# Attention sign mask on ScalarE and VectorE, half-split of the layer-0 value preparation, and retimed prepare and warm-up points

A Trainium2 kernel in raw Bass, reviewed for correctness before it was run.

## The reference

~~~python
import numpy as np
import jax
import jax.numpy as jnp
def _softmax(x, axis=-1):
    return jax.nn.softmax(x, axis=axis)
def _gelu(x):
    return jax.nn.gelu(x, approximate=True)
def _silu(x):
    return jax.nn.silu(x)
def _sigmoid(x):
    return jax.nn.sigmoid(x)
def _layernorm(x, axis=-1, eps=1e-05):
    m = jnp.mean(x, axis=axis, keepdims=True)
    v = jnp.var(x, axis=axis, keepdims=True)
    return (x - m) / jnp.sqrt(v + eps)
def _scatter_add(tgt, idx, src, axis=0):
    return tgt.at[idx].add(src)
def _segment_sum(src, seg, n):
    return jax.ops.segment_sum(src, seg, n)
kernel_name = 'mk_adj_preln_d4_adj_r2_cf9ea5'
def setup_inputs(seed: int=0):
    np.random.seed(seed)
    _w = jnp.asarray
    def _rec_inputs():
        import jax
        import jax.numpy as jnp
        _gk = jax.random.key(seed)
        x = -0.000929 + 1 * jax.random.normal(jax.random.fold_in(_gk, 1), (8, 2048, 64), jnp.float32)
        _a = jax.random.bernoulli(jax.random.fold_in(_gk, 2), 0.00195312, (8, 2048, 2048))
        _a = jnp.logical_or(_a, jnp.swapaxes(_a, -1, -2))
        _a = jnp.logical_or(_a, jnp.eye(2048, dtype=bool))
        _af = _a.astype(jnp.float32)
        _af = _af * jax.random.uniform(jax.random.fold_in(_gk, 3), (8, 2048, 2048), jnp.float32, 0.05, 1)
        adj = _af
        return (x, adj)
    x, adj = _rec_inputs()
    def _L0_gnn_setup():
        import jax, jax.numpy as jnp
        import numpy as np
        B, N, C, R = (4, 2048, 64, 16)
        EPS = 1e-12
        key = jax.random.key(seed)
        k_x, k_w, k_u = jax.random.split(key, 3)
        x = jax.random.normal(k_x, (B, N, C), dtype=jnp.float32)
        W = jax.random.uniform(k_w, (B, N, N), dtype=jnp.float32)
        U = 0.01 * jax.random.normal(k_u, (N, R), dtype=jnp.float32)
        w_scale = jnp.asarray(1.0, dtype=jnp.float32)
        return {'x': x, 'W': W, 'U': U, 'w_scale': w_scale}
    _L0_gnn_all = _L0_gnn_setup()
    _L0_gnn_in = {k: v for k, v in _L0_gnn_all.items() if k in ('U', 'w_scale')}
    del _L0_gnn_all
    def _L1_gnn_setup():
        import jax, jax.numpy as jnp
        import numpy as np
        ALPHA = 0.2
        NEG_INF = -9000000000000000.0
        key = jax.random.key(seed)
        k1, k2, k3, k4 = jax.random.split(key, 4)
        B, N, F_in, F_out = (32, 512, 64, 64)
        h = jax.random.normal(k1, (B, N, F_in), dtype=jnp.float32)
        adj = (jax.random.uniform(k2, (B, N, N)) < 0.05).astype(jnp.float32)
        adj = jnp.maximum(adj, jnp.eye(N, dtype=jnp.float32)[None])
        W = jax.random.normal(k3, (F_in, F_out), dtype=jnp.float32) * 0.1
        a = jax.random.normal(k4, (2 * F_out, 1), dtype=jnp.float32) * 0.1
        return {'h': h, 'adj': adj, 'W': W, 'a': a}
    _L1_gnn_all = _L1_gnn_setup()
    _L1_gnn_in = {k: v for k, v in _L1_gnn_all.items() if k in ('W', 'a')}
    del _L1_gnn_all
    def _L2_gnn_setup():
        import jax, jax.numpy as jnp
        import numpy as np
        B, N, H = (4, 2048, 64)
        key = jax.random.key(seed)
        ks = jax.random.split(key, 12)
        s = 1.0 / np.sqrt(H)
        h = jax.random.normal(ks[0], (B, N, H), dtype=jnp.float32)
        A = jax.random.uniform(ks[1], (B, N, N), dtype=jnp.float32)
        W1 = jax.random.normal(ks[2], (H, H), dtype=jnp.float32) * s
        b1 = jnp.zeros((H,), dtype=jnp.float32)
        W2 = jax.random.normal(ks[3], (H, H), dtype=jnp.float32) * s
        b2 = jnp.zeros((H,), dtype=jnp.float32)
        W_ih = jax.random.normal(ks[4], (3 * H, H), dtype=jnp.float32) * s
        b_ih = jnp.zeros((3 * H,), dtype=jnp.float32)
        W_hh = jax.random.normal(ks[5], (3 * H, H), dtype=jnp.float32) * s
        b_hh = jnp.zeros((3 * H,), dtype=jnp.float32)
        return {'h': h, 'A': A, 'W1': W1, 'b1': b1, 'W2': W2, 'b2': b2, 'W_ih': W_ih, 'b_ih': b_ih, 'W_hh': W_hh, 'b_hh': b_hh}
    _L2_gnn_all = _L2_gnn_setup()
    _L2_gnn_in = {k: v for k, v in _L2_gnn_all.items() if k in ('W1', 'b1', 'W2', 'b2', 'W_ih', 'b_ih', 'W_hh', 'b_hh')}
    del _L2_gnn_all
    def _L3_gnn_setup():
        import jax, jax.numpy as jnp
        import numpy as np
        B, L, C, OUT = (32, 512, 64, 64)
        BN_EPS = 1e-05
        key = jax.random.key(seed)
        kH, kA, kW = jax.random.split(key, 3)
        H = jax.random.normal(kH, (B, L, C), dtype=jnp.float32)
        A = jax.random.uniform(kA, (B, L, L), dtype=jnp.float32)
        gamma = jnp.ones((C,), jnp.float32)
        beta = jnp.zeros((C,), jnp.float32)
        W = jax.random.normal(kW, (C, OUT), dtype=jnp.float32) * 0.05
        b = jnp.zeros((OUT,), jnp.float32)
        return {'H': H, 'A': A, 'gamma': gamma, 'beta': beta, 'W': W, 'b': b}
    _L3_gnn_all = _L3_gnn_setup()
    _L3_gnn_in = {k: v for k, v in _L3_gnn_all.items() if k in ('gamma', 'beta', 'W', 'b')}
    del _L3_gnn_all
    return {'x': x, 'adj': adj, 'L0_gnn_U': _L0_gnn_in['U'], 'L0_gnn_w_scale': _L0_gnn_in['w_scale'], 'L1_gnn_W': _L1_gnn_in['W'], 'L1_gnn_a': _L1_gnn_in['a'], 'L2_gnn_W1': _L2_gnn_in['W1'], 'L2_gnn_b1': _L2_gnn_in['b1'], 'L2_gnn_W2': _L2_gnn_in['W2'], 'L2_gnn_b2': _L2_gnn_in['b2'], 'L2_gnn_W_ih': _L2_gnn_in['W_ih'], 'L2_gnn_b_ih': _L2_gnn_in['b_ih'], 'L2_gnn_W_hh': _L2_gnn_in['W_hh'], 'L2_gnn_b_hh': _L2_gnn_in['b_hh'], 'L3_gnn_gamma': _L3_gnn_in['gamma'], 'L3_gnn_beta': _L3_gnn_in['beta'], 'L3_gnn_W': _L3_gnn_in['W'], 'L3_gnn_b': _L3_gnn_in['b']}
def reference(x, adj, L0_gnn_U, L0_gnn_w_scale, L1_gnn_W, L1_gnn_a, L2_gnn_W1, L2_gnn_b1, L2_gnn_W2, L2_gnn_b2, L2_gnn_W_ih, L2_gnn_b_ih, L2_gnn_W_hh, L2_gnn_b_hh, L3_gnn_gamma, L3_gnn_beta, L3_gnn_W, L3_gnn_b):
    import jax
    import jax.numpy as jnp
    def _L0_gnn_ref(x, W, U, w_scale):
        import jax, jax.numpy as jnp
        import numpy as np
        B, N, C, R = (4, 2048, 64, 16)
        EPS = 1e-12
        Ws = 0.5 * (W + jnp.swapaxes(W, -1, -2))
        A = jax.nn.sigmoid(U @ U.T)
        K = Ws * A[None, :, :]
        deg = jnp.maximum(K.sum(axis=-1), EPS)
        d = jax.lax.rsqrt(deg)
        K = K * d[:, :, None] * d[:, None, :]
        return w_scale * jnp.einsum('bnm,bmc->bnc', K, x)
    def _L1_gnn_ref(h, adj, W, a):
        import jax, jax.numpy as jnp
        import numpy as np
        ALPHA = 0.2
        NEG_INF = -9000000000000000.0
        F_out = W.shape[1]
        Wh = jnp.matmul(h, W)
        a1, a2 = (a[:F_out, 0], a[F_out:, 0])
        s1 = Wh @ a1
        s2 = Wh @ a2
        e = s1[:, :, None] + s2[:, None, :]
        e = jnp.where(e > 0, e, ALPHA * e)
        attn_logits = jnp.where(adj > 0, e, NEG_INF)
        attention = jax.nn.softmax(attn_logits, axis=-1)
        h_out = jnp.matmul(attention, Wh)
        return jax.nn.elu(h_out)
    def _L2_gnn_ref(h, A, W1, b1, W2, b2, W_ih, b_ih, W_hh, b_hh):
        import jax, jax.numpy as jnp
        import numpy as np
        B, N, H = (4, 2048, 64)
        m = jax.nn.relu(jnp.einsum('bnh,hk->bnk', h, W1) + b1)
        m = jax.nn.relu(jnp.einsum('bnh,hk->bnk', m, W2) + b2)
        msg = jax.nn.relu(jnp.einsum('bij,bjh->bih', A, m))
        gi = jnp.einsum('bnh,gh->bng', msg, W_ih) + b_ih
        gh = jnp.einsum('bnh,gh->bng', h, W_hh) + b_hh
        i_r, i_z, i_n = jnp.split(gi, 3, axis=-1)
        h_r, h_z, h_n = jnp.split(gh, 3, axis=-1)
        r = jax.nn.sigmoid(i_r + h_r)
        z = jax.nn.sigmoid(i_z + h_z)
        n = jnp.tanh(i_n + r * h_n)
        return (1.0 - z) * n + z * h
    def _L3_gnn_ref(H, A, gamma, beta, W, b):
        import jax, jax.numpy as jnp
        import numpy as np
        B, L, C, OUT = (32, 512, 64, 64)
        BN_EPS = 1e-05
        batch, l, c = H.shape
        Hf = H.reshape(batch * l, c)
        mean = Hf.mean(axis=0)
        var = jnp.mean((Hf - mean) ** 2, axis=0)
        Hn = ((Hf - mean) * jax.lax.rsqrt(var + BN_EPS) * gamma + beta).reshape(batch, l, c)
        d = A.sum(axis=2)
        A_norm = jnp.sqrt(d)[:, :, None] * A * jax.lax.rsqrt(d)[:, None, :]
        A_hat = jnp.eye(l, dtype=A.dtype) - A_norm
        X = Hn @ W + b
        out = jnp.einsum('bij,bjo->bio', A_hat, X)
        return jax.nn.leaky_relu(out, negative_slope=0.01)
    h = jnp.maximum(_layernorm(x, axis=-1), 0.0)
    x = x + _L0_gnn_ref(h, adj, L0_gnn_U, L0_gnn_w_scale)
    h = jnp.maximum(_layernorm(x, axis=-1), 0.0)
    x = x + _L1_gnn_ref(h, adj, L1_gnn_W, L1_gnn_a)
    h = jnp.maximum(_layernorm(x, axis=-1), 0.0)
    x = x + _L2_gnn_ref(h, adj, L2_gnn_W1, L2_gnn_b1, L2_gnn_W2, L2_gnn_b2, L2_gnn_W_ih, L2_gnn_b_ih, L2_gnn_W_hh, L2_gnn_b_hh)
    h = jnp.maximum(_layernorm(x, axis=-1), 0.0)
    x = x + _L3_gnn_ref(h, adj, L3_gnn_gamma, L3_gnn_beta, L3_gnn_W, L3_gnn_b)
    return x
_drawn_inputs = setup_inputs
def setup_inputs(seed=0):
    import zlib
    import numpy as np
    out = dict(_drawn_inputs(seed))
    spreads = {'L2_gnn_b1': (0.0, 0.1),
     'L2_gnn_b2': (0.0, 0.1),
     'L2_gnn_b_ih': (0.0, 0.377),
     'L2_gnn_b_hh': (0.0, 0.559),
     'L3_gnn_gamma': (1.0, 0.2),
     'L3_gnn_beta': (0.0, 0.1),
     'L3_gnn_b': (0.0, 0.1)}
    factors = {'L0_gnn_U': 64.0}
    for name, (base, spread) in spreads.items():
        noise = np.random.default_rng([zlib.crc32(name.encode()), seed]).standard_normal(out[name].shape)
        drawn = base * np.exp(spread * noise) if base else spread * noise
        out[name] = jnp.asarray(drawn.astype(out[name].dtype))
    for name, factor in factors.items():
        out[name] = (out[name] * factor).astype(out[name].dtype)
    return out
~~~

## The kernel before

This version passed the check below.

Parts that the change does not touch are left out, as marked.

~~~python
from contextlib import ExitStack
import concourse.bass as bass
from concourse import mybir
ALU = mybir.AluOpType
ACT = mybir.ActivationFunctionType
AX = mybir.AxisListType.X
F32 = mybir.dt.float32
F16 = mybir.dt.float16
BF16 = mybir.dt.bfloat16
I32 = mybir.dt.int32
P = 128
CB = 4
MAT_SCALE = 1024.0
VEC_SCALE = 64.0
UNSCALE = 1.0 / (MAT_SCALE * VEC_SCALE)
ATT_SCALE = 1024.0
RING = 5
WARM = (68, 36, 10, 24)
FIN = 4
LEAD = 1
LATE = 3
STEEP = float(2 ** 40)
LN_EPS = 1e-5
BN_EPS = 1e-5
DEG_EPS = 1e-12
RSQRT_STEPS = 11
LN_STEPS = 6 + RSQRT_STEPS
U_SCALE = 16.0
W_SCALE = 256.0
class Chain:
    def __init__(self, eng, sem, base):
        self.eng, self.sem, self.base, self.n = eng, sem, base, 0
    def do(self, ins):
        ins.then_inc(self.sem, 1)
        self.n += 1
    def settle(self, back=0):
        self.eng.wait_ge(self.sem, self.base + (self.n - back))
    def link(self, ins):
        self.do(ins)
# ... lines 40 to 48 left out
def gnn_kernel(nc, x, adj, U, w_scale, L1W, L1a, W1, b1, W2, b2, W_ih, b_ih, W_hh, b_hh,
               gamma, beta, L3W, L3b, out, xs, vs):
    B, N, C = x.shape
    R = U.shape[1]
    NB = N // P
    NQ = NB // CB
    D = C + 1
    UK = 3 * R
    chunks = [(n, k) for n in range(NB) for k in range(n // CB + 1)]
    NCH = len(chunks)
    first_chunk = [chunks.index((n, 0)) for n in range(NB)]
    off_diag = [min(CB, n - CB * k) for n, k in chunks]
    up_index = [sum(1 for c in off_diag[:i] if c > 0) for i in range(NCH)]
    NUP = sum(1 for c in off_diag if c > 0)
    UPS = ((NUP + 1) // 2, NUP // 2)
    TCH = NB * NQ
# ... lines 65 to 69 left out
    with ctx:
        def sb(name, shape, dt):
            return ctx.enter_context(nc.sbuf_tensor(name, shape, dt))
        def sem(name):
            return ctx.enter_context(nc.semaphore(name))
        mat = sb("mat", [P, NB, NB, 2, P], F16)
        rows = sb("rows", [P, 2, N], F32)
        cols = sb("cols", [P, 2, NB, P], F32)
        s1row = cols[:, 0, :, :].rearrange("p i c -> p (i c)")
        m1T = s1row
        h_att = s1row[:, 0:NB * C].rearrange("p (i c) -> p i c", c=C)
        h_sq = s1row[:, NB * C:2 * NB * C].rearrange("p (i c) -> p i c", c=C)
        c16 = cols[:, 1, :, :].rearrange("p i c -> p (i c)").bitcast(F16)
        hs = c16[:, 0:NB * P].rearrange("p (i c) -> p i c", c=P)
        hT = c16[:, NB * P:2 * NB * P]
        u_nat = cols[:, 0, :, :].rearrange("p i c -> p (i c)").bitcast(F16)[:, 0:2 * NB * UK] \
            .rearrange("p (o i c) -> p o i c", o=2, i=NB)
        cat = sb("cat", [P, NB, 2 * C + 1], F32)
        h = cat[:, :, C:2 * C]
        h1 = cat[:, :, C:2 * C + 1]
        xt = sb("xt", [P, NB, C], F32)
        vec = sb("vec", [P, NB, 2 * D], F16)
        vec_d = sb("vec_d", [P, NB, 2 * D], F16)
        u_st = vec_d[:, :, :].rearrange("p i c -> p (i c)")[0:UK, 0:N]
        vout = vec_d[:, :, :].bitcast(F32)
        tmp = sb("tmp", [P, NB, D], F32)
        scr = sb("scr", [P, 6 * 512], F32)
        a_sum_b = scr[:, 0:1024].rearrange("p (s n) -> p s n", s=2)
        s_sig_b = scr[:, 1024:2048].rearrange("p (s n) -> p s n", s=2)
        k_f32_b = scr[:, 2048:3072].rearrange("p (s n) -> p s n", s=2)
        half = scr[:, :].bitcast(F16).rearrange("p (s n) -> p s n", n=512)
        pos_b, neg_b = half[:, 0:RING, :], half[:, RING:2 * RING, :]
        t_rz = scr[:, 0:512].rearrange("p (i c) -> p i c", i=CB)
        t_pre = scr[:, 512:768].rearrange("p (i c) -> p i c", i=CB)
        t_n = scr[:, 768:1024].rearrange("p (i c) -> p i c", i=CB)
        t_w = scr[:, 1024:1280].rearrange("p (i c) -> p i c", i=CB)
        msum = scr[:, 1280:1280 + CB * D].rearrange("p (i c) -> p i c", i=CB)
        catT = scr[:, 1600:1600 + CB * P]
        yred = sb("yred", [P, 2, 8 * D], F32)
        u_mv = yred[:, :, :].rearrange("p a c -> p (a c)").bitcast(F16)[0:UK, 0:N]
        nsum = yred[:, 0, :].rearrange("p (s c) -> p s c", c=D)
        nwt = yred[:, 1, :].rearrange("p (s c) -> p s c", c=D)
        yq = sb("yq", [P, CB, C], F32)
        rsum = sb("rsum", [P, NB, NQ], F32)
        st = sb("st", [P, 8, NB], F32)
        mean, var, deg, rstd, dinv, tn, dscale, sqd = (st[:, i, :] for i in range(8))
        var_deg, roots, root_tmp = (st[:, i:i + 2, :].rearrange("p t i -> p (t i)") for i in (1, 3, 5))
        coef = sb("coef", [P, 4, NB], F32)
        s2st = sb("s2st", [P, NB], F32)
        small = sb("small", [P, 4], F32)
        wsc = sb("wsc", [P, 1], F32)
        ident = sb("ident", [P, P], F32)
        ident16 = sb("ident16", [P, P], F16)
        zeros16 = sb("zeros16", [P, P], F16)
# ... lines 124 to 143 left out
        e_last = yred[0:1, 0, 2 * C:2 * C + D]
        a12 = scr[0:C, 0:2]
        g_rz = scr[:, 128:256]
        g_n = scr[:, 256:384]
        bih = scr[0:C, 384:384 + 3 * C]
        bhh = scr[0:C, 576:576 + 3 * C]
        bsum = scr[0:C, 768:1024]
        bhi = scr[0:C, 1024:1152].bitcast(F16)
        blo = scr[0:C, 1152:1280].bitcast(F16)
        waT = scr[0:C, 1280:1280 + P]
        wa = scr[:, 1408:1408 + C + 2]
        wa_s = scr[:, 1480:1480 + C + 2]
        w1s = scr[:, 1552:1552 + C]
        fold = yred[0:C, 0, 0:D]
        fmat = mat[:, :, :, :, :].rearrange("p j i s c -> p (j i s c)").bitcast(F32)
        fin_v = [fmat[:, t * NB * D:(t + 1) * NB * D].rearrange("p (i c) -> p i c", c=D) for t in range(FIN)]
        fin_x = [fmat[:, FIN * NB * D + t * NB * C:FIN * NB * D + (t + 1) * NB * C]
                 .rearrange("p (i c) -> p i c", c=C) for t in range(FIN)]
        fin_vt = [scr[:, 0:512], scr[:, 512:1024]]
        fin_r = [scr[:, 1024:1280], scr[:, 1280:1536]]
        fin_y = [scr[:, 1536:1792], scr[:, 1792:2048]]
        t_elu = scr[:, 2816:2816 + CB * C].rearrange("p (i c) -> p i c", c=C)
        tp = ctx.enter_context(nc.psum_tensor("tp", [P, 2, 512], F32))
        acc = [ctx.enter_context(nc.psum_tensor(f"acc{i}", [P, 3, 512], F32)) for i in range(2)]
# ... lines 168 to 192 left out
        kup_done = [sem(f"kup_done{i}") for i in range(2)]
        deg_done, deg_read, dh_done, v0_hi, v0_done, y_done, y_read, x1_done = (
            sem(n) for n in ("deg_done", "deg_read", "dh_done", "v0_hi", "v0_done", "y_done", "y_read", "x1_done"))
        ln0_step, h0_ready, deg_step, y_step, v_step, f_step = (
            sem(n) for n in ("ln0_step", "h0_ready", "deg_step", "y_step", "v_step", "f_step"))
        a2t_done, ahi_done, alo_done = (sem(n) for n in ("a2t_done", "ahi_done", "alo_done"))
        h_ready, ht_t, ht_cp, wh_mm, s1_mm, s1_cp, mx_in, mx_t, mx_r, mx_b = (sem(n) for n in (
            "h_ready", "ht_t", "ht_cp", "wh_mm", "s1_mm", "s1_cp", "mx_in", "mx_t", "mx_r", "mx_b"))
        nb_done, wh_read, hatt_ready, hs_hi, hs_lo, p_step = (sem(n) for n in (
            "nb_done", "wh_read", "hatt_ready", "hs_hi", "hs_lo", "p_step"))
        sq_done, v3_step = sem("sq_done"), sem("v3_step")
        coef_in, coef_done, bw_ready, bw_hi, b_ready, g1_done, g2_pool, g2_dve, pos_done, g_used = (sem(n) for n in (
            "coef_in", "coef_done", "bw_ready", "bw_hi", "b_ready", "g1_done", "g2_pool", "g2_dve", "pos_done", "g_used"))
        acc_done, acc_read, elu_in, elu_exp, m1_mm, m1_cp, m_mm, m_sum, v_hi, v_ready = (sem(n) for n in (
            "acc_done", "acc_read", "elu_in", "elu_exp", "m1_mm", "m1_cp", "m_mm", "m_sum", "v_hi", "v_ready"))
        msg_in, msg_done, cat_t, cat_cp, gate_mm, rz_done, pre_done, n_done, gru_done = (sem(n) for n in (
            "msg_in", "msg_done", "cat_t", "cat_cp", "gate_mm", "rz_done", "pre_done", "n_done", "gru_done"))
        x3_ready, m3_in, v3_done = sem("x3_ready"), sem("m3_in"), sem("v3_done")
        f_mm, f_vt, f_vtcp, f_out, f_relu, f_y, f_add = (sem(n) for n in (
            "f_mm", "f_vt", "f_vtcp", "f_out", "f_relu", "f_y", "f_add"))
        def known(b, k):
            return isinstance(b, int) and b * NCH + k <= 0
        def pool_g2(g):
            return g - g // 3
        POOL_G2 = pool_g2(TCH)
        PREP_AT = (8, 16, 24, 32, 38)
        HT_AT = 13
        block = ctx.enter_context(nc.Block())
        W_DMAS = 19
        SET_POOL, SET_IDENT, SET_WAT, SET_WA, SET_DVE = 10, 1, 16, 27, 29
        DEG_STEPS, V_STEPS = 3 + RSQRT_STEPS, 124
        F_SUMS, F_FOLD, F_ALL = 1, 21, 22
        @block.sync
        def _(sp):
            sp.dma_start(tmp[:, :, 0:R], U.rearrange("(i p) r -> p i r", p=P)).then_inc(w_in, 16)
            sp.dma_start(wsc[:, :], w_scale.partition_broadcast(P)).then_inc(w_in, 16)
            for o in (0, C):
                sp.dma_start(wa[o:o + C, 0:C], L1W).then_inc(w_in, 16)
                sp.dma_start(w1s[o:o + C, :], W1).then_inc(w_in, 16)
            for t in range(2):
                sp.dma_start(a12[:, t:t + 1], L1a[C * t:C * t + C, :]).then_inc(w_in, 16)
            sp.dma_start(w2s[:, :], W2).then_inc(w_in, 16)
            sp.dma_start(b1s[:, :], b1.rearrange("(c o) -> c o", o=1)).then_inc(w_in, 16)
            sp.dma_start(b2s[:, :], b2.partition_broadcast(P)).then_inc(w_in, 16)
            sp.dma_start(g_rz[:, 0:C], W_ih[0:2 * C, :]).then_inc(w_in, 16)
            sp.dma_start(g_rz[:, C:2 * C], W_hh[0:2 * C, :]).then_inc(w_in, 16)
            sp.wait_ge(set_pool, 1)
# ... lines 240 to 265 left out
            with sp.Fori(1, B) as b:
                for n in range(NB):
                    load_step(b, n, False)
                    if n == 1:
                        sp.wait_ge(v0_done, b)
                        sp.dma_start(h, xv[b]).then_inc(x0_in, 16)
                store_x1(b - 1)
# ... lines 273 to 325 left out
        USES = NB // 2
# ... lines 327 to 332 left out
        def _(pe):
# ... lines 334 to 395 left out
            def y_block(b, i, part=None):
                if part is not None and part > 0:
                    pass
                elif i == 0:
                    pe.wait_ge(v0_done, b + 1)
                    for o in range(2):
                        pe.wait_ge(kup_done[o], b * UPS[o] + UPS[o])
# ... lines 403 to 591 left out
            def final_transposed(t, c):
# ... lines 593 to 597 left out
                ins.then_inc(f_vt, 1)
            stay_warm(acc[0][:, 0, :], WARM[3])
            with pe.Fori(0, B // FIN) as t:
                final_transposed(t, 0)
# ... lines 602 to 613 left out
        def _(act):
            def k_sig(b, ck):
                w = (min(CB, chunks[ck][0] + 1 - CB * chunks[ck][1])) * P
                act.wait_ge(slog_done, b * NCH + (ck + 1))
                if not known(b, ck - 1):
                    act.wait_ge(kf_done, b * NCH + (ck - 1))
                act.activation(s_sig_b[:, ck % 2, 0:w], s_ps[:, ck % 2, 0:w], ACT.Sigmoid,
                               scale=1.0 / (U_SCALE * U_SCALE)).then_inc(sig_done, 1)
            def k_hi(b, ck):
                n, k = chunks[ck]
                m0, m1 = CB * k, min(CB * k + CB, n + 1)
                act.wait_ge(kf_done, b * NCH + (ck + 1))
                if not isinstance(b, int):
                    act.wait_ge(y_done, (b - 1) * NB + (n + 1))
                act.activation(mat[:, n, m0:m1, 0, :],
                               k_f32_b[:, ck % 2, 0:(m1 - m0) * P].rearrange("p (i c) -> p i c", c=P),
                               ACT.Copy).then_inc(khi_done, 1)
            def k_up(b, ck):
                n, k = chunks[ck]
                off, u = off_diag[ck], up_index[ck]
                if off <= 0 or u % 2 == 1:
                    return
                act.wait_ge(kup_t, b * NUP + (u + 1))
                act.activation(mat[:, CB * k:CB * k + off, n, :, :],
                               k_ps[u % 2][:, 0:off * 2 * P].rearrange("p (m s c) -> p m s c", s=2, c=P),
                               ACT.Copy).then_inc(kup_done[0], 1)
            def k_batch(b):
                for ck in range(NCH + LATE + 1):
                    if ck < NCH:
                        k_sig(b, ck)
                    if ck >= LATE + 1:
                        k_up(b, ck - LATE - 1)
                    if 1 <= ck <= NCH:
                        k_hi(b, ck - 1)
                act.wait_ge(dh_done, b + 1)
                act.activation(vec[:, :, 0:C], tmp[:, :, 0:C], ACT.Copy, scale=VEC_SCALE).then_inc(v0_hi, 1)
            k_batch(0)
            with act.Fori(1, B) as b:
                k_batch(b)
            def a_hi(b, c, wide):
                i, k = c // NQ, c % NQ
                act.wait_ge(a2t_done, b * TCH + (c + 1))
                act.activation(mat[:, CB * k:CB * k + CB, i, 0, :],
                               t_bank(c, wide).rearrange("p (j c) -> p j c", c=P), ACT.Copy,
                               scale=MAT_SCALE).then_inc(ahi_done, 1)
            for c in range(TCH):
                a_hi(0, c, False)
            def h_parts(b, layer, half):
                src, ready = (h_att, hatt_ready) if layer == 1 else (h, h_ready)
                act.wait_ge(ready, b * 2 + (half + 1))
                s = slice(8 * half, 8 * half + 8)
                act.activation(hs[:, s, 0:C], src[:, s, :], ACT.Copy).then_inc(hs_hi, 1)
            def h_copy(b, layer):
                for half in range(2):
                    act.wait_ge(ht_t, (b * 2 + (layer - 1)) * 2 + (half + 1))
                    act.activation(hT[:, half * 8 * P:(half + 1) * 8 * P], hT_ps[layer - 1][half], ACT.Copy).then_inc(ht_cp, 1)
            def layer1(b):
                for c in range(NQ):
                    act.wait_ge(s1_mm, b * NQ + (c + 1))
                    act.activation(s1row[:, c * 512:(c + 1) * 512], s1_ps[c], ACT.Copy,
                                   scale=1.0 / W_SCALE).then_inc(s1_cp, 1)
                act.wait_ge(coef_in, b + 1)
                act.activation(coef[:, :, :], coef[:, :, :], ACT.Exp, scale=1.0 / W_SCALE).then_inc(coef_done, 1)
                for half in range(2):
                    for t in range(2):
                        act.wait_ge(bw_ready, b * 4 + (2 * half + t + 1))
                        if half == 0 and t == 1:
                            act.wait_ge(v3_out, b * 16 + 16)
                        act.activation((vec, vec_d)[t][:, 8 * half:8 * half + 8, 0:D], tmp[:, 8 * t:8 * t + 8, :],
                                       ACT.Copy).then_inc(bw_hi, 1)
                for g in range(TCH):
                    q, j = g // NB, g % NB
                    if g >= RING:
                        act.wait_ge(g_used, b * TCH + (g - RING + 1))
                    act.activation(pos_b[:, g % RING, :], s1row[:, q * 512:(q + 1) * 512], ACT.Sigmoid,
                                   bias=s2st[:, j:j + 1], scale=STEEP).then_inc(pos_done, 1)
                    if q >= 1 and j == 5:
                        elu(b, q - 1)
                elu(b, NQ - 1)
            def elu(b, q):
                act.wait_ge(elu_in, b * NQ + (q + 1))
                act.activation(t_elu, t_elu, ACT.Exp).then_inc(elu_exp, 1)
            def layer2(b):
                for half in range(2):
                    h_parts(b, 2, half)
                h_copy(b, 2)
                for c in range(NQ):
                    act.wait_ge(m1_mm, b * NQ + (c + 1))
                    src = acc[0][0:C, c, :] if c < 2 else acc[1][0:C, 0, :] if c == 2 else tp[0:C, 0, :]
                    act.activation(m1T[0:C, c * 512:(c + 1) * 512], src, ACT.Relu, bias=b1s[:, 0:1],
                                   scale=1.0 / W_SCALE).then_inc(m1_cp, 1)
                for half in range(2):
                    s = slice(8 * half, 8 * half + 8)
                    act.wait_ge(m_sum, b * 2 + (half + 1))
                    act.activation(vec[:, s, 0:C], tmp[:, s, 0:C], ACT.Relu, scale=VEC_SCALE).then_inc(v_hi, 1)
                def gate_copies(q):
                    act.wait_ge(cat_t, b * NQ + (q + 1))
                    if q >= 1:
                        act.wait_ge(gate_mm, b * NQ + q)
                    act.activation(catT, tp[:, q % 2, :], ACT.Copy).then_inc(cat_cp, 1)
                    act.wait_ge(gate_mm, b * NQ + (q + 1))
                    if q >= 1:
                        act.wait_ge(gru_done, b * NQ + q)
                    for i in range(2):
                        ins = act.activation(t_rz[:, 2 * i:2 * i + 2, :], gate_ps[i][:, :, 0:2 * C], ACT.Tanh, scale=0.5)
                    ins.then_inc(rz_done, 1)
                def n_gate(q):
                    act.wait_ge(pre_done, b * NQ + (q + 1))
                    act.activation(t_n, t_pre, ACT.Tanh).then_inc(n_done, 1)
                for q in range(NQ):
                    if q >= 1:
                        gate_copies(q - 1)
                    act.wait_ge(msg_in, b * NQ + (q + 1))
                    act.activation(cat[:, CB * q:CB * q + CB, 0:C], msum[:, :, 0:C], ACT.Relu,
                                   scale=UNSCALE).then_inc(msg_done, 1)
                    if q >= 1:
                        n_gate(q - 1)
                gate_copies(NQ - 1)
                n_gate(NQ - 1)
            def layer3(b, follow):
                for half in range(2):
                    s = slice(8 * half, 8 * half + 8)
                    act.wait_ge(m3_in, b * 2 + (half + 1))
                    act.activation(vec[:, s, 0:D], tmp[:, s, :], ACT.Copy, scale=VEC_SCALE).then_inc(v_hi, 1)
                if follow:
                    for c in range(TCH):
                        a_hi(b + 1, c, True)
                        if c == PREP_AT[3] + 3:
                            for half in range(2):
                                h_parts(b + 1, 1, half)
# ... lines 744 to 755 left out
            def final_copy(t, c):
                act.wait_ge(f_vt, t * (FIN * NQ) + (c + 1))
                act.activation(fin_vt[c % 2][0:D, :], tp[0:D, c % 2, :], ACT.Copy).then_inc(f_vtcp, 1)
            with act.Fori(0, B // FIN) as t:
                final_copy(t, 0)
                for c in range(FIN * NQ):
# ... lines 762 to 764 left out
                    if c >= 2:
                        act.wait_ge(f_y, t * (FIN * NQ) + (c - 1))
                    act.activation(fin_r[c % 2], acc[c % 2][:, 0, 0:CB * C], ACT.Relu, scale=0.99).then_inc(f_relu, 1)
        @block.gpsimd
        def _(pool):
# ... lines 770 to 782 left out
            with pool.Fori(0, B) as b:
                for ck, (n, k) in enumerate(chunks):
                    m0, m1 = CB * k, min(CB * k + CB, n + 1)
                    pool.wait_ge(khi_done, b * NCH + (ck + 1))
                    pool.tensor_tensor(mat[:, n, m0:m1, 1, :],
                                       k_f32_b[:, ck % 2, 0:(m1 - m0) * P].rearrange("p (i c) -> p i c", c=P),
                                       mat[:, n, m0:m1, 0, :], ALU.subtract).then_inc(klo_done, 1)
            with pool.Fori(0, B) as b:
                for g in range(TCH):
                    if g % 3 < 2:
                        pool.wait_ge(g1_done, b * TCH + (g + 1))
                        pool.tensor_tensor(neg_b[:, g % RING, :], neg_b[:, g % RING, :], pos_b[:, g % RING, :],
                                           ALU.subtract).then_inc(g2_pool, 1)
                pool.wait_ge(x3_ready, b * 2 + 2)
                pool.tensor_tensor(h_sq, h, h, ALU.mult).then_inc(sq_done, 1)
# ... lines 798 to 808 left out
        def _(dve):
# ... lines 810 to 862 left out
            ch.link(dve.tensor_copy(w1_hi[:, :], w1s))
            ch.do(dve.tensor_tensor(w1_lo[:, :], w1s, w1_hi[:, :], ALU.subtract))
            ch.do(dve.tensor_copy(wa1_hi[:, :], wa_hi[:, C:C + 1].to_broadcast([P, P])))
            ch.link(dve.tensor_copy(wa1_lo[:, :], wa_lo[:, C:C + 1].to_broadcast([P, P])))
            assert ch.n == SET_WA, ch.n
            dve.wait_ge(set_pe, 3)
# ... lines 869 to 873 left out
            def k_sum(b, ck):
                n, k = chunks[ck]
                w = min(CB, n + 1 - CB * k) * P
                if k == 0:
                    row_landed(dve, b, n)
# ... lines 879 to 883 left out
            def k_mul(b, ck):
                n, k = chunks[ck]
                w = min(CB, n + 1 - CB * k) * P
                dve.wait_ge(sig_done, b * NCH + (ck + 1))
                dve.wait_ge(asum_done, b * NCH + (ck + 1))
# ... lines 889 to 902 left out
            def y_post(b, q):
# ... lines 904 to 909 left out
                dve.tensor_tensor(yq[:, :, :], yq[:, :, :],
                                  dscale[:, CB * q:CB * q + CB].unsqueeze(2).to_broadcast([P, CB, C]),
                                  ALU.mult).then_inc(y_step, 1)
                dve.wait_ge(y_step, b * NQ + (q + 1))
# ... lines 914 to 916 left out
            def k_batch(b, last):
# ... lines 918 to 929 left out
                        if n == 9:
                            dve.wait_ge(x0_in, b * 16 + 16)
                            centred(ln, h, h, (0, 8))
                        if n == 10:
                            centred(ln, h, h, (8, NB))
                        if n == 11:
                            rsqrt(ln, dve, rstd, var, tn)
                        if n == 12:
                            scaled(h, h0_ready, (0, 8))
                            scaled(h, h0_ready, (8, NB))
                assert ln.n == 6 + LN_STEPS, ln.n
                ch = Chain(dve, deg_step, b * DEG_STEPS)
                dve.wait_ge(kf_done, b * NCH + NCH)
                ch.link(dve.tensor_reduce(deg, rsum[:, :, :], AX, ALU.add))
                dve.wait_ge(deg_done, b + 1)
                dve.tensor_tensor(deg, deg, deg_ps, ALU.add).then_inc(deg_read, 1)
                dve.wait_ge(deg_read, b + 1)
                dve.wait_ge(h0_ready, b * 2 + 2)
                ch.link(dve.tensor_scalar(deg, deg, 1.0 / MAT_SCALE, DEG_EPS, ALU.mult, ALU.max))
                rsqrt(ch, dve, dinv, deg, tn)
                ch.do(dve.tensor_scalar(dscale, dinv, wsc[:, 0:1], UNSCALE, ALU.mult, ALU.mult))
                dve.tensor_tensor(tmp[:, :, 0:C], h, dinv.unsqueeze(2).to_broadcast([P, NB, C]),
                                  ALU.mult).then_inc(dh_done, 1)
                dve.wait_ge(v0_hi, b + 1)
                dve.scalar_tensor_tensor(out=vec[:, :, C:2 * C], in0=tmp[:, :, 0:C], scalar=VEC_SCALE,
                                         in1=vec[:, :, 0:C], op0=ALU.mult, op1=ALU.subtract).then_inc(v0_done, 1)
                assert ch.n == DEG_STEPS, ch.n
            k_batch(0, None)
            with dve.Fori(1, B) as b:
                k_batch(b, b - 1)
            def a_lo(b, c, wide):
                i, k = c // NQ, c % NQ
                dve.wait_ge(ahi_done, b * TCH + (c + 1))
                dve.scalar_tensor_tensor(out=mat[:, CB * k:CB * k + CB, i, 1, :],
                                         in0=t_bank(c, wide).rearrange("p (j c) -> p j c", c=P), scalar=MAT_SCALE,
                                         in1=mat[:, CB * k:CB * k + CB, i, 0, :], op0=ALU.mult,
                                         op1=ALU.subtract).then_inc(alo_done, 1)
            for c in range(TCH):
                if c % (NQ * CB) == NQ * (CB - 1):
                    y_post(B - 1, c // (NQ * CB))
                a_lo(0, c, False)
            def wide(v, q=None):
                if q is None:
                    return v.unsqueeze(2).to_broadcast([P, NB, C])
                return v[:, CB * q:CB * q + CB].unsqueeze(2).to_broadcast([P, CB, C])
            def low_part(b, layer, half):
                src = h_att if layer == 1 else h
                s = slice(8 * half, 8 * half + 8)
                dve.wait_ge(hs_hi, (b * 2 + (layer - 1)) * 2 + (half + 1))
                dve.tensor_tensor(hs[:, s, C:2 * C], src[:, s, :], hs[:, s, 0:C], ALU.subtract).then_inc(hs_lo, 1)
            def prepare(b, part, ch):
                if part == 0:
# ... lines 982 to 993 left out
            def layer1(b, ch):
# ... lines 995 to 1003 left out
                ch.link(dve.scalar_tensor_tensor(out=tn, in0=var, scalar=0.2, in1=var, op0=ALU.mult, op1=ALU.max))
                ch.do(dve.tensor_tensor(coef[:, 0, :], var, tn, ALU.subtract))
                ch.do(dve.scalar_tensor_tensor(out=coef[:, 1, :], in0=var, scalar=0.2, in1=tn, op0=ALU.mult,
                                               op1=ALU.subtract))
                ch.do(dve.tensor_scalar(coef[:, 2, :], s2, top, None, ALU.subtract))
                ch.do(dve.tensor_scalar(s2st[:, :], s2, STEEP / W_SCALE, None, ALU.mult))
                ch.settle(1)
# ... lines 1011 to 1013 left out
                for half in range(2):
                    s = slice(8 * half, 8 * half + 8)
                    for t in range(2):
                        w, part = coef[:, 2 + t, s], tmp[:, 8 * t:8 * t + 8, :]
                        if half == 1:
                            dve.wait_ge(b_ready, b * 2 + 1)
                        ins = dve.tensor_tensor(part[:, :, 0:C], wh_ps[:, s, :],
                                                w.unsqueeze(2).to_broadcast([P, 8, C]), ALU.mult)
                        if half == 1 and t == 1:
                            ins.then_inc(wh_read, 1)
                        dve.tensor_scalar(part[:, :, C:D], w.unsqueeze(2), W_SCALE, None, ALU.mult).then_inc(bw_ready, 1)
                    for t in range(2):
                        v = (vec, vec_d)[t]
                        dve.wait_ge(bw_hi, b * 4 + (2 * half + t + 1))
                        ins = dve.tensor_tensor(v[:, s, D:2 * D], tmp[:, 8 * t:8 * t + 8, :], v[:, s, 0:D], ALU.subtract)
                    ins.then_inc(b_ready, 1)
                dve.wait_ge(s1_cp, b * NQ + NQ)
                def neighbours(g):
                    q, j = g // NB, g % NB
                    if g >= RING:
                        dve.wait_ge(g_used, b * TCH + (g - RING + 1))
                    dve.tensor_scalar(neg_b[:, g % RING, :].rearrange("p (i c) -> p i c", c=P),
                                      mat[:, j, CB * q:CB * q + CB, 0, :], 0.0, None, ALU.is_gt).then_inc(nb_done, 1)
                def positive(g):
                    dve.wait_ge(nb_done, b * TCH + (g + 1))
                    dve.wait_ge(pos_done, b * TCH + (g + 1))
                    dve.tensor_tensor(pos_b[:, g % RING, :], neg_b[:, g % RING, :], pos_b[:, g % RING, :],
                                      ALU.mult).then_inc(g1_done, 1)
                def negative(g):
                    if g % 3 == 2:
                        dve.wait_ge(g1_done, b * TCH + (g + 1))
                        dve.tensor_tensor(neg_b[:, g % RING, :], neg_b[:, g % RING, :], pos_b[:, g % RING, :],
                                          ALU.subtract).then_inc(g2_dve, 1)
                def post(q):
                    a = acc[q % 2]
                    dve.wait_ge(acc_done, b * (3 * NQ) + (q + 1))
                    for bank in range(3):
                        k = min(3, 2 * CB - 3 * bank)
                        ins = dve.tensor_reduce(nsum[:, 3 * bank:3 * bank + k, :],
                                                a[:, bank, 0:k * 2 * D].rearrange("p (i s c) -> p i c s", s=2, c=D),
                                                AX, ALU.add)
                    ins.then_inc(acc_read, 1)
                    dve.wait_ge(acc_read, b * (3 * NQ) + (q + 1))
                    for t in range(2):
                        ch.do(dve.tensor_tensor(nwt[:, CB * t:CB * t + CB, :], nsum[:, CB * t:CB * t + CB, :],
                                                coef[:, t, CB * q:CB * q + CB].unsqueeze(2).to_broadcast([P, CB, D]),
                                                ALU.mult))
                    ch.settle()
                    ch.link(dve.tensor_tensor(nsum[:, 0:CB, :], nwt[:, 0:CB, :], nwt[:, CB:2 * CB, :], ALU.add))
                    den = tn[:, 0:CB]
                    ch.link(dve.reciprocal(den.unsqueeze(2), nsum[:, 0:CB, C:D]))
                    ch.link(dve.tensor_tensor(yq[:, :, :], nsum[:, 0:CB, 0:C],
                                              den.unsqueeze(2).to_broadcast([P, CB, C]), ALU.mult))
                    dve.tensor_scalar(t_elu, yq[:, :, :], 0.0, None, ALU.min).then_inc(elu_in, 1)
                    return q
                def post_end(q):
# ... lines 1070 to 1089 left out
            def values(b, ch, half):
                s = slice(8 * half, 8 * half + 8)
                ch.do(dve.tensor_tensor(tmp[:, s, 0:C], h[:, s, :], dinv[:, s].unsqueeze(2).to_broadcast([P, 8, C]),
                                        ALU.mult))
                dve.tensor_copy(tmp[:, s, C:D], dinv[:, s].unsqueeze(2)).then_inc(m3_in, 1)
            def layer2(b, ch):
                centred(ch, xt, h, (8, NB))
# ... lines 1097 to 1099 left out
                for half in range(2):
                    low_part(b, 2, half)
                ch.do(dve.memset(vec[:, :, C:D], VEC_SCALE))
                ch.do(dve.memset(vec[:, :, 2 * D - 1:2 * D], 0.0))
                for half in range(2):
                    s = slice(8 * half, 8 * half + 8)
                    dve.wait_ge(m_mm, b * 2 + (half + 1))
                    dve.tensor_tensor(tmp[:, s, 0:C], m_ps[:, s, :], b2s[:, :].unsqueeze(1).to_broadcast([P, 8, C]),
                                      ALU.add).then_inc(m_sum, 1)
                for half in range(2):
                    s = slice(8 * half, 8 * half + 8)
                    dve.wait_ge(v_hi, b * 4 + (half + 1))
                    ch.link(dve.tensor_scalar(tmp[:, s, 0:C], tmp[:, s, 0:C], 0.0, VEC_SCALE, ALU.max, ALU.mult))
                    dve.tensor_tensor(vec[:, s, D:D + C], tmp[:, s, 0:C], vec[:, s, 0:C],
                                      ALU.subtract).then_inc(v_ready, 1)
                def message(q):
                    dve.wait_ge(acc_done, b * (3 * NQ) + NQ + (q + 1))
# ... lines 1117 to 1123 left out
                    dve.wait_ge(acc_read, b * (3 * NQ) + NQ + (q + 1))
                    dve.tensor_scalar(deg[:, CB * q:CB * q + CB].unsqueeze(2), msum[:, :, C:D], UNSCALE, None,
                                      ALU.mult).then_inc(msg_in, 1)
                def gru(q):
                    dve.wait_ge(rz_done, b * NQ + (q + 1))
                    for k in range(2):
                        s = slice(2 * k, 2 * k + 2)
                        ch.do(dve.scalar_tensor_tensor(out=t_w[:, s, :], in0=t_rz[:, s, 0:C], scalar=1.0,
                                                       in1=gate_ps[k][:, :, 3 * C:4 * C], op0=ALU.add, op1=ALU.mult))
# ... lines 1133 to 1162 left out
            def layer3(b, ch, follow):
                def values_low(half):
                    s = slice(8 * half, 8 * half + 8)
                    dve.wait_ge(v_hi, b * 4 + 2 + (half + 1))
                    dve.scalar_tensor_tensor(out=vec[:, s, D:2 * D], in0=tmp[:, s, :], scalar=VEC_SCALE,
                                             in1=vec[:, s, 0:D], op0=ALU.mult, op1=ALU.subtract).then_inc(v_ready, 1)
                layer_norm(ch, xt, h, x3_ready, (8, NB))
                dve.wait_ge(x3_ready, b * 2 + 2)
# ... lines 1171 to 1243 left out
_INS = ['x', 'adj', 'L0_gnn_U', 'L0_gnn_w_scale', 'L1_gnn_W', 'L1_gnn_a', 'L2_gnn_W1', 'L2_gnn_b1', 'L2_gnn_W2',
        'L2_gnn_b2', 'L2_gnn_W_ih', 'L2_gnn_b_ih', 'L2_gnn_W_hh', 'L2_gnn_b_hh', 'L3_gnn_gamma', 'L3_gnn_beta',
        'L3_gnn_W', 'L3_gnn_b']
def kernel(**inputs):
# ... lines 1248 to 1253 left out
    for name in _INS:
        a = _np.ascontiguousarray(inputs[name])
        arrays[f"in_{name}_dram"] = a
        args.append(nc.dram_tensor(f"in_{name}_dram", a.shape, _mybir.dt.from_np(a.dtype), kind="ExternalInput").ap())
    b, n, c = inputs["x"].shape
    out = nc.dram_tensor("out_0_dram", (b, n, c), _mybir.dt.float32, kind="ExternalOutput").ap()
    xs = nc.dram_tensor("x_scratch", (b, P, n // P, c), _mybir.dt.float32, kind="Internal").ap()
    vs = nc.dram_tensor("v_scratch", (b, P, n // P, c + 1), _mybir.dt.float32, kind="Internal").ap()
# ... lines 1262 to 1265 left out
~~~

## The change

The layer-1 score sign no longer comes from a steep Sigmoid. ScalarE writes a steep Relu in bfloat16, and VectorE takes the minimum of that and the 0/1 neighbour mask, which again gives a 0/1 positive mask in float16. The layer-0 scaled values now go through ScalarE and VectorE in two halves of eight blocks, so the high-part copy of one half overlaps the low-part work of the other. The next batch's layer norm is prepared a few transpose chunks earlier, and the counts of warm-up matmuls are retuned.

~~~diff
--- before.py
+++ after.py
@@ -14,9 +14,9 @@
 VEC_SCALE = 64.0
 UNSCALE = 1.0 / (MAT_SCALE * VEC_SCALE)
 ATT_SCALE = 1024.0
 RING = 5
-WARM = (68, 36, 10, 24)
+WARM = (68, 48, 10, 12)
 FIN = 4
 LEAD = 1
 LATE = 3
 STEEP = float(2 ** 40)
@@ -98,8 +98,9 @@
         s_sig_b = scr[:, 1024:2048].rearrange("p (s n) -> p s n", s=2)
         k_f32_b = scr[:, 2048:3072].rearrange("p (s n) -> p s n", s=2)
         half = scr[:, :].bitcast(F16).rearrange("p (s n) -> p s n", n=512)
         pos_b, neg_b = half[:, 0:RING, :], half[:, RING:2 * RING, :]
+        large_b = scr[:, :].bitcast(BF16).rearrange("p (s n) -> p s n", n=512)[:, 0:RING, :]
         t_rz = scr[:, 0:512].rearrange("p (i c) -> p i c", i=CB)
         t_pre = scr[:, 512:768].rearrange("p (i c) -> p i c", i=CB)
         t_n = scr[:, 768:1024].rearrange("p (i c) -> p i c", i=CB)
         t_w = scr[:, 1024:1280].rearrange("p (i c) -> p i c", i=CB)
@@ -214,9 +215,9 @@
             return isinstance(b, int) and b * NCH + k <= 0
         def pool_g2(g):
             return g - g // 3
         POOL_G2 = pool_g2(TCH)
-        PREP_AT = (8, 16, 24, 32, 38)
+        PREP_AT = (6, 12, 20, 28, 34)
         HT_AT = 13
         block = ctx.enter_context(nc.Block())
         W_DMAS = 19
         SET_POOL, SET_IDENT, SET_WAT, SET_WA, SET_DVE = 10, 1, 16, 27, 29
@@ -644,10 +645,12 @@
                     if ck >= LATE + 1:
                         k_up(b, ck - LATE - 1)
                     if 1 <= ck <= NCH:
                         k_hi(b, ck - 1)
-                act.wait_ge(dh_done, b + 1)
-                act.activation(vec[:, :, 0:C], tmp[:, :, 0:C], ACT.Copy, scale=VEC_SCALE).then_inc(v0_hi, 1)
+                for half in range(2):
+                    s = slice(8 * half, 8 * half + 8)
+                    act.wait_ge(dh_done, b * 2 + (half + 1))
+                    act.activation(vec[:, s, 0:C], tmp[:, s, 0:C], ACT.Copy, scale=VEC_SCALE).then_inc(v0_hi, 1)
             k_batch(0)
             with act.Fori(1, B) as b:
                 k_batch(b)
             def a_hi(b, c, wide):
@@ -684,9 +687,9 @@
                 for g in range(TCH):
                     q, j = g // NB, g % NB
                     if g >= RING:
                         act.wait_ge(g_used, b * TCH + (g - RING + 1))
-                    act.activation(pos_b[:, g % RING, :], s1row[:, q * 512:(q + 1) * 512], ACT.Sigmoid,
+                    act.activation(large_b[:, g % RING, :], s1row[:, q * 512:(q + 1) * 512], ACT.Relu,
                                    bias=s2st[:, j:j + 1], scale=STEEP).then_inc(pos_done, 1)
                     if q >= 1 and j == 5:
                         elu(b, q - 1)
                 elu(b, NQ - 1)
@@ -947,13 +950,17 @@
                 dve.wait_ge(h0_ready, b * 2 + 2)
                 ch.link(dve.tensor_scalar(deg, deg, 1.0 / MAT_SCALE, DEG_EPS, ALU.mult, ALU.max))
                 rsqrt(ch, dve, dinv, deg, tn)
                 ch.do(dve.tensor_scalar(dscale, dinv, wsc[:, 0:1], UNSCALE, ALU.mult, ALU.mult))
-                dve.tensor_tensor(tmp[:, :, 0:C], h, dinv.unsqueeze(2).to_broadcast([P, NB, C]),
-                                  ALU.mult).then_inc(dh_done, 1)
-                dve.wait_ge(v0_hi, b + 1)
-                dve.scalar_tensor_tensor(out=vec[:, :, C:2 * C], in0=tmp[:, :, 0:C], scalar=VEC_SCALE,
-                                         in1=vec[:, :, 0:C], op0=ALU.mult, op1=ALU.subtract).then_inc(v0_done, 1)
+                for s in (slice(0, 8), slice(8, NB)):
+                    dve.tensor_tensor(tmp[:, s, 0:C], h[:, s, :], dinv[:, s].unsqueeze(2).to_broadcast([P, 8, C]),
+                                      ALU.mult).then_inc(dh_done, 1)
+                for half in range(2):
+                    s = slice(8 * half, 8 * half + 8)
+                    dve.wait_ge(v0_hi, b * 2 + (half + 1))
+                    ins = dve.scalar_tensor_tensor(out=vec[:, s, C:2 * C], in0=tmp[:, s, 0:C], scalar=VEC_SCALE,
+                                                   in1=vec[:, s, 0:C], op0=ALU.mult, op1=ALU.subtract)
+                ins.then_inc(v0_done, 1)
                 assert ch.n == DEG_STEPS, ch.n
             k_batch(0, None)
             with dve.Fori(1, B) as b:
                 k_batch(b, b - 1)
@@ -1036,10 +1043,10 @@
                                       mat[:, j, CB * q:CB * q + CB, 0, :], 0.0, None, ALU.is_gt).then_inc(nb_done, 1)
                 def positive(g):
                     dve.wait_ge(nb_done, b * TCH + (g + 1))
                     dve.wait_ge(pos_done, b * TCH + (g + 1))
-                    dve.tensor_tensor(pos_b[:, g % RING, :], neg_b[:, g % RING, :], pos_b[:, g % RING, :],
-                                      ALU.mult).then_inc(g1_done, 1)
+                    dve.tensor_tensor(pos_b[:, g % RING, :], neg_b[:, g % RING, :], large_b[:, g % RING, :],
+                                      ALU.min).then_inc(g1_done, 1)
                 def negative(g):
                     if g % 3 == 2:
                         dve.wait_ge(g1_done, b * TCH + (g + 1))
                         dve.tensor_tensor(neg_b[:, g % RING, :], neg_b[:, g % RING, :], pos_b[:, g % RING, :],
~~~

## The check

The check is the build for the chip, then a run in the instruction-level simulator with its race detector on. The run must end, and the outputs must be finite and agree with the reference within bounds. The ways it can end:

A. it passes
B. a data race: two accesses to the same memory (SBUF, PSUM or DRAM) that nothing orders, a PSUM bank conflict among them
C. a semaphore race: a wait that different increments can meet, or an increment or clear that is not ordered with a wait and can change what the wait sees
D. deadlock or hang: instructions wait on each other for ever, whether the build finds the cycle, the simulator stops, or the run times out
E. NaN or inf turns up in an output or on the way
F. wrong values: finite, but they differ from the reference by more than the check allows
G. a read of memory that was never written or still holds another tile's data, or an access out of bounds
H. the build refuses the kernel: no space, an operand or instruction that the hardware rules do not allow, or a check of the builder such as low-precision accumulation
I. the chip stops the program with an error

## The review, before the run

**Sign mask, values.** `s1row` holds s1, because the copy out of PSUM uses `scale=1.0 / W_SCALE`. `s2st` is `s2 * STEEP / W_SCALE`. The activation therefore forms 2^40·(s1+s2), as it did before.

Relu gives 0 for negative sums. For a positive sum of 0.01 it gives about 1e10, and for a sum of 10 about 1e13. Those would overflow float16, but the output view is `bitcast(BF16)`, whose range holds them.

`ALU.min` against a mask of exactly 0 or 1 yields 0 or 1, unless 0 < s1+s2 < 2^-40. Leaky ReLU is continuous there, so such a pair costs nothing. No infinity or NaN arises, and the float16 output is exact.

**Sign mask, memory.** `large_b` is slots 0 to 4 of 512 two-byte elements in `scr`, byte for byte the same as `pos_b`. `neg_b` starts at slot 5, and `t_elu` at float32 column 2816 lies beyond both.

The minimum is in place, with equal element size and identical addresses. ScalarE refills a slot only after `act.wait_ge(g_used, b * TCH + (g - RING + 1))`. VectorE reads after `pos_done`, and GpSimd reads after `g1_done`. None of these counts changed.

Mixed input dtypes already occur in this kernel, as in `w1_lo` from float32 and float16. Relu with a bias pointer and a scale is already used in `layer2`.

**Half-split counts.** `dh_done` now rises by 2 per batch, and ScalarE waits for `b * 2 + (half + 1)`. `v0_hi` also rises by 2, and VectorE waits for the same form. At b=7 the waits are 15 and 16, and the totals end at 16.

`v0_done` still rises once per batch, on the second low-part instruction. The visible waits, `sp.wait_ge(v0_done, b)` and `pe.wait_ge(v0_done, b + 1)`, stay correct. Putting the increment on the last of several in-order VectorE instructions matches the existing `b_ready` pattern.

**Half-split hazards.** Both `dh_done` instructions are issued before the first `v0_hi` wait, so no cycle forms. While VectorE writes `tmp[:, 8:16]`, ScalarE reads `tmp[:, 0:8]`. While VectorE writes `vec[:, 0:8, C:2 * C]`, ScalarE writes `vec[:, 8:16, 0:C]`. Both pairs are disjoint.

The same-engine read of `tmp` is ordered through ScalarE by `dh_done` and `v0_hi`. Old `vec` contents are protected because `k_hi` has already waited for all of the previous batch's `y_done`. None of the split instructions goes through `ch`, so the `DEG_STEPS` assertion holds. The slices have eight blocks each, matching `to_broadcast([P, 8, C])`.

**Prepare points.** This is the least certain place, because `prepare` and the layer-3 loop are only partly visible. ScalarE runs `h_parts` at `PREP_AT[3] + 3`, now 31. That sits between part 3 at 28 and part 4 at 34, the same +3 and +3 spacing as 32, 35 and 38. So `hatt_ready` is produced before ScalarE blocks, and `hs_hi` before `low_part` needs it.

Part 0 at c=6 needs the next `xt`. If VectorE stalls there, `a_lo(5)` is done. Even two transpose banks let TensorE finish c=7, which frees row 1. The sync queue could then reach the row-3 load, so a hang needs the `xt` load to sit later than that.

Points 12 and 28 may coincide with a layer-3 post if that loop uses the visible `y_post` cadence. That would matter only if the two are mutually exclusive branches or share live scratch. `h_att` overlays `m1T`, whose readers VectorE has already waited for through `m_mm`. It does not overlap `h_sq`. `hs` was last read in layer 2.

**Warm-up counts.** 36→48 and 24→12 change the number of `stay_warm` dummy matmuls. No visible semaphore count depends on them.

The remaining doubts are a hidden wait on `dh_done` or `v0_hi`, or an order that depended on the old prepare points. No visible line supports either.

Chances: A 79%, B 5%, C 1%, D 6%, E 1%, F 4%, G 1%, H 2%, I 1%.

Forecast: A

## The result

The version passed the check.

## An earlier try

An earlier version of this change produced NaN or inf:

~~~text
NonfiniteError: scr has 48647 nonfinite elements, 74.22943115234375%
~~~

From that version to this one:

~~~diff
--- before.py
+++ after.py
@@ -93,18 +93,19 @@
         u_st = vec_d[:, :, :].rearrange("p i c -> p (i c)")[0:UK, 0:N]
         vout = vec_d[:, :, :].bitcast(F32)
         tmp = sb("tmp", [P, NB, D], F32)
         scr = sb("scr", [P, 6 * 512], F32)
         a_sum_b = scr[:, 0:1024].rearrange("p (s n) -> p s n", s=2)
         s_sig_b = scr[:, 1024:2048].rearrange("p (s n) -> p s n", s=2)
         k_f32_b = scr[:, 2048:3072].rearrange("p (s n) -> p s n", s=2)
         half = scr[:, :].bitcast(F16).rearrange("p (s n) -> p s n", n=512)
         pos_b, neg_b = half[:, 0:RING, :], half[:, RING:2 * RING, :]
+        large_b = scr[:, :].bitcast(BF16).rearrange("p (s n) -> p s n", n=512)[:, 0:RING, :]
         t_rz = scr[:, 0:512].rearrange("p (i c) -> p i c", i=CB)
         t_pre = scr[:, 512:768].rearrange("p (i c) -> p i c", i=CB)
         t_n = scr[:, 768:1024].rearrange("p (i c) -> p i c", i=CB)
         t_w = scr[:, 1024:1280].rearrange("p (i c) -> p i c", i=CB)
         msum = scr[:, 1280:1280 + CB * D].rearrange("p (i c) -> p i c", i=CB)
         catT = scr[:, 1600:1600 + CB * P]
         yred = sb("yred", [P, 2, 8 * D], F32)
         u_mv = yred[:, :, :].rearrange("p a c -> p (a c)").bitcast(F16)[0:UK, 0:N]
         nsum = yred[:, 0, :].rearrange("p (s c) -> p s c", c=D)
@@ -681,19 +682,19 @@
                         act.wait_ge(bw_ready, b * 4 + (2 * half + t + 1))
                         if half == 0 and t == 1:
                             act.wait_ge(v3_out, b * 16 + 16)
                         act.activation((vec, vec_d)[t][:, 8 * half:8 * half + 8, 0:D], tmp[:, 8 * t:8 * t + 8, :],
                                        ACT.Copy).then_inc(bw_hi, 1)
                 for g in range(TCH):
                     q, j = g // NB, g % NB
                     if g >= RING:
                         act.wait_ge(g_used, b * TCH + (g - RING + 1))
-                    act.activation(pos_b[:, g % RING, :], s1row[:, q * 512:(q + 1) * 512], ACT.Relu,
+                    act.activation(large_b[:, g % RING, :], s1row[:, q * 512:(q + 1) * 512], ACT.Relu,
                                    bias=s2st[:, j:j + 1], scale=STEEP).then_inc(pos_done, 1)
                     if q >= 1 and j == 5:
                         elu(b, q - 1)
                 elu(b, NQ - 1)
             def elu(b, q):
                 act.wait_ge(elu_in, b * NQ + (q + 1))
                 act.activation(t_elu, t_elu, ACT.Exp).then_inc(elu_exp, 1)
             def layer2(b):
                 for half in range(2):
@@ -1037,19 +1038,19 @@
                 def neighbours(g):
                     q, j = g // NB, g % NB
                     if g >= RING:
                         dve.wait_ge(g_used, b * TCH + (g - RING + 1))
                     dve.tensor_scalar(neg_b[:, g % RING, :].rearrange("p (i c) -> p i c", c=P),
                                       mat[:, j, CB * q:CB * q + CB, 0, :], 0.0, None, ALU.is_gt).then_inc(nb_done, 1)
                 def positive(g):
                     dve.wait_ge(nb_done, b * TCH + (g + 1))
                     dve.wait_ge(pos_done, b * TCH + (g + 1))
-                    dve.tensor_tensor(pos_b[:, g % RING, :], neg_b[:, g % RING, :], pos_b[:, g % RING, :],
+                    dve.tensor_tensor(pos_b[:, g % RING, :], neg_b[:, g % RING, :], large_b[:, g % RING, :],
                                       ALU.min).then_inc(g1_done, 1)
                 def negative(g):
                     if g % 3 == 2:
                         dve.wait_ge(g1_done, b * TCH + (g + 1))
                         dve.tensor_tensor(neg_b[:, g % RING, :], neg_b[:, g % RING, :], pos_b[:, g % RING, :],
                                           ALU.subtract).then_inc(g2_dve, 1)
                 def post(q):
                     a = acc[q % 2]
                     dve.wait_ge(acc_done, b * (3 * NQ) + (q + 1))
~~~

## Which parts matter

Each of these was run through the same check:

- the change without its part at lines 18 to 18 (from `WARM = (68, 36, 10, 24)`) of the kernel before: passed the check
- the change without its part at lines 648 to 649 (from `act.wait_ge(dh_done, b + 1)`) of the kernel before: failed with a data race ("RaceCondition: Single-core race (core 0) / READ(tmp) without proper synchronization with prior op WRITE(tmp) which is DVE instruction #169, but this READ is only synchronized with DVE instructions through #168. / Prior Instruction I-11375 : DVE TensorTensor out=[dt.float32@tmp_set+520:[[1040, 128], [65, 8], [1, 64]]] in=[dt.float32@cat_set+1096:[[2064, 128], [129, 8], [1, 64]], dt.float32@st_set+72:[[128, 128], [1, 8], [0, 64]]] op=AluOpType.mult  update:S[dh_done]++1")
- the change without its part at lines 951 to 1041 (from `dve.tensor_tensor(tmp[:, :, 0:C], h, dinv.unsqueeze(2).to_broadcast([P`) of the kernel before: read memory that it had not written, or went out of bounds ("RuntimeError: Attempt to read data for sbuf tensor vec (id: 11) accessed memory that's partially uninitialized")

## Why

**The sign mask's number format.** ScalarE writes `ACT.Relu` with `scale=STEEP`, so a positive sum of 0.01 becomes about 1e10. The float16 maximum is 65504, so in float16 any sum above about 6e-8 (65504 / 2^40) overflows.

The earlier try decides this. It wrote the same Relu into `pos_b`, which is float16, and stopped with "scr has 48647 nonfinite elements, 74.22943115234375%". That is 48647 of 65536, and 65536 is 128 partitions times 512, the size of one ring slot.

A minimum of infinity with a 0 or 1 mask would be finite again. The check refused the intermediate all the same. The whole diff from that version to this one is the view `large_b`, which names the same bytes with `bitcast(BF16)`, and its use by the writer and by the reader. bfloat16 holds these values.

**Writer and reader must change together.** `positive` reads `large_b` and writes `pos_b` in place at the same addresses and element size. A reader left on `pos_b` would take bfloat16 bits as float16. That slip on its own was not run.

The ring's order did not change: `g_used` before the refill, `pos_done` before the minimum, `g1_done` before the subtraction. In `ALU.min`, a positive sum of at least 2^-40 gives exactly the neighbour mask, and a negative sum gives 0.

**`dh_done`, two increments per batch.** VectorE writes `tmp` in two halves, each with `.then_inc(dh_done, 1)`. ScalarE waits for `b * 2 + (half + 1)` and reads only that half.

With the old ScalarE lines kept, `act.wait_ge(dh_done, b + 1)` is met in batch 0 by the first half, while the activation reads all sixteen blocks. That run failed with a data race on `tmp`. The write it names starts at `tmp_set+520`, which is 8 × 65, block 8: the second half.

**`v0_hi`, two increments per batch.** ScalarE now raises it once per half, and VectorE waits for `b * 2 + (half + 1)` before it reads `vec[:, s, 0:C]`.

The run without lines 951 to 1041 restored VectorE's undivided form with its wait for `b + 1`. In batch 0 the first half's increment meets that wait, and the instruction reads all of `vec[:, :, 0:C]`. The second half is not written by then: ScalarE waits there for a `dh_done` of 2, and in that batch the undivided form raises it only to 1. The run ended in a read of `vec` that was "partially uninitialized", which fits. The same part also restored the multiply in `positive`, so the run says nothing about that multiply.

**`v0_done`, still one per batch.** `ins.then_inc(v0_done, 1)` sits on the second low-part instruction, so waits such as `pe.wait_ge(v0_done, b + 1)` keep their meaning. On the first instruction it could have released readers before the second half existed. That slip was not run.

**Warm-up counts.** The change without the `WARM` line also passed, so the new counts are not needed for the check.

**Prepare points.** `PREP_AT` had no run of its own. The pass shows that the new points neither hang nor race in the simulator. It does not show how much slack they leave.

## On a chip

A simulator pass does not show whether the new `WARM` and `PREP_AT` values keep TensorE at full clock. The Trainium skill's TensorE page says the clock gate follows a free-running activity window, so the useful amount of warm-up varies from run to run. No chip timing is shown.

## The review in hindsight

The forecast was right. Two steps carried it.

The first was the range argument: "Those would overflow float16, but the output view is `bitcast(BF16)`, whose range holds them." The earlier try failed on exactly the first half of that sentence.

The second was counting `dh_done` and `v0_hi` at two per batch on both sides: "At b=7 the waits are 15 and 16, and the totals end at 16." The two runs that restored one side alone failed as that count predicts. With the raising side at two per batch and the waiting side still at one, the first increment releases a read of both halves.

The statement that no visible semaphore count depends on the warm-up numbers agrees with the run without the `WARM` line.

The section on the prepare points rested on suppositions about parts left out, and it said so. Calling it the least certain place was fair. The pass closes it for this simulator without confirming each step of that argument.

## What to carry to other kernels

When one instruction that raises a semaphore is split into several that each raise it, change the wait on the other engine in the same edit, and work out for each partner which part of the data the first increment covers. An undivided reader that kept its old wait behind a divided writer raced in one run here and read unwritten memory in the other.

When a saturating function is replaced by an unbounded one, check the largest scaled value against the dtype of the stored intermediate. In this check a later minimum does not rescue an infinity that has already been written.
